# A change to a kernel

A Trainium2 kernel in raw Bass. Each change is traced through the code before it is run; then its result is given, and at the end why.

## The inputs

From the reference program:

~~~python
kernel_name = 'mk_recurrent_d1_jaxref_r8_d2db1f'
~~~

The reference program's inputs, by name, type and shape:

~~~text
L0_attn_hidden_states: float32 [2, 1024, 512]
L0_attn_w_attn: float32 [512, 1536]
L0_attn_b_attn: float32 [1536]
L0_attn_w_proj: float32 [512, 512]
L0_attn_b_proj: float32 [512]
L0_ffn_gate: float32 [8, 16]
L0_ffn_kernel: float32 [512, 512]
L0_ffn_bias: float32 [512]
L0_ffn_lora_A: float32 [16, 32, 512]
L0_ffn_lora_B: float32 [16, 512, 32]
L0_ffn_lora_A_shared: float32 [32, 512]
L0_ffn_lora_B_shared: float32 [512, 32]
~~~

## The kernel

This version passes the check below. Parts that the changes do not touch are left out, as marked.

~~~python
from contextlib import ExitStack
import concourse.bass as bass
from concourse import mybir
F32 = mybir.dt.float32
BF16 = mybir.dt.bfloat16
F16 = mybir.dt.float16
I32 = mybir.dt.int32
ALU = mybir.AluOpType
AX = mybir.AxisListType
ACT = mybir.ActivationFunctionType
P = 128
BATCH, SEQ, HID = 2, 1024, 512
TOK = BATCH * SEQ
HEADS = 32
HD = HID // HEADS
KT = HID // P
HG = 4
DT_HEADS = P // HD
DTS = HEADS // DT_HEADS
STEPS = 4
CH = 512
CHUNKS = SEQ // CH
QT = SEQ // P
CT = CH // P
PIECES = 3
HALF = 64
PAIRS = HG // 2
PROD = 3 * HD
ALIBI0 = PROD
NEGMAX0 = PROD + PIECES
ROWS_MAX = NEGMAX0
ROWS_ALL = NEGMAX0 + 2
Q_PIECES = [0, 0, 1]
K_PIECES = [0, 1, 0]
STACKED = 16 * 2 * (2 * len(Q_PIECES) + 1)
NEGROWS = 16 * 2
NEG_UNIT = 2.0 ** 6
TWICE = {1.0: float.fromhex('0x1.0078p-7'), NEG_UNIT: float.fromhex('0x1.00a8p+41')}
QK_TOP = 2.0 ** 7
QK_CAP = 2.0
SCALE = 1.0 / HD
NEG = -3.0e38
EPS = 1e-5
HALVES = 2
PASSES = [(0, 0), (0, 1), (1, 0)]
X_SCALE = 2.0 ** 11
W_SCALE = 2.0 ** 14
EXPONENT = 0x7F800000
SMALLEST = 1e-18
VC = 2 * HD
LORAS, RANK, GROUPS = 16, 32, 8
GTOK = TOK // GROUPS
NR = LORAS * RANK
RC = 2 * RANK
UNITS = [(c, kb) for c in range(CHUNKS) for kb in range(CT * (c + 1))]
NU = len(UNITS)
SLOTS = 8
ROW = [t % 2 * (QT // 2) + t // 2 for t in range(QT)]
def slots(t, at):
    return ROW[t] * SLOTS + at
FILLS = [(((4, 0, 4),), slots(4, 0)), (((0, 0, 1), (2, 0, 3)), slots(0, 7)), (((5, 0, 4),), slots(5, 2)),
         (((1, 0, 2), (3, 0, 2)), slots(1, 6)), (((6, 0, 4),), slots(6, 3)), (((4, 4, 1), (6, 4, 3)), slots(4, 7)),
         (((7, 0, 4),), slots(7, 0)), (((3, 2, 2), (5, 4, 2)), slots(3, 6)), (((7, 4, 4),), slots(7, 4))]
MAXES = [(2 * pair + half, f) for pair in range(PAIRS) for f in range(len(FILLS)) for half in range(2)]
NM = len(MAXES)
PER_UNIT = NM // NU
HALF_U, HALF_M = NU // 2, NM // 2
RING, GATE_RING = 3, 4
QUARTER = CH // 2
PER_FFN = 4
GATE_ORDER = [4 * i + t for i in range(TOK // P // 4) for t in (0, 2, 1, 3)]
FIRST_MAXES = [(0, i) for i in range(NM)] + [(1, i) for i in range(HALF_M)]
PARTS = [(dt, b, 0, CHUNKS, DT_HEADS) for dt in range(DTS) for b in range(BATCH)][:-1]\
    + [(DTS - 1, BATCH - 1, 1, 1, HG), (DTS - 1, BATCH - 1, 0, 1, DT_HEADS)]
LAST = len(PARTS) - 1
ROUND_ODD = LAST - 1
LINKS = 3
NT = TOK // P
QK_AT = (3, 7)
NEG_AT = -(-NM // PER_FFN)
INVERSE_AT, NORMAL_AT = (CT, 2), (7, 5)
LAST_AT = {ROUND_ODD: (1, 5), LAST: (6, 9)}
WP_AT = 13
AHEAD, BY_ACT, BUFFERS = 14, 9, 5
THIRDS = range(KT - 1)
def firsts(i):
    return [(i, k) for k in THIRDS]
PROJ_AT = {(1, 0): firsts(0), (1, 2): firsts(1), (1, 4): firsts(2), (1, 6): firsts(3),
           (2, 0): firsts(4), (2, 2): firsts(5), (2, 4): firsts(6), (2, 6): firsts(7), (2, 8): firsts(8),
           (2, 9): [(0, 3)], (2, 10): [(1, 3)], (2, 11): [(2, 3)], (3, 0): [(3, 3)]}
for n in range(1, 10, 2):
    i = 9 + n // 2
    PROJ_AT[3, n], PROJ_AT[3, n + 1] = firsts(i)[:2], firsts(i)[2:]
for i in range(4, QT):
    PROJ_AT[3, 2 * (i - 3)].append((i, KT - 1))
ADD_ORDER = (*range(10), 14, 10, 15, 11, 12, 13)
END_POOL = (8, 9, 10, 11, 13)
def added_with(i):
    return ADD_ORDER.index(i) + 1
FILL = {0: ("qk", 0), 2: ("qk", 1), 4: ("qk", 2), 6: ("qk", 3), 7: ("neg",), 8: ("v",), 10: ("v",)}
WEIGHTS_AT = 3
EMPTY = {n + 1: what for n, what in FILL.items()}
def width(n):
    c, kb = UNITS[n]
    return CH - max(0, kb - CT * c) * P
def diagonal(n):
    c, kb = UNITS[n]
    return kb >= CT * c
def count_of(n):
    return 2 * PER_UNIT // 3 * (1 + n % 2)
def maxes_of(n, near, far):
    at = sum(map(count_of, range(n % HALF_U)))
    if n < HALF_U:
        return [(1, HALF_M + at + i) for i in range(0, count_of(n), 2)] if near else []
    return [(2, at + i) for i in range(0, count_of(n), 2)] if far else []
def rows_of(half, n):
    return slice(half * HALF, half * HALF + n)
class Plan:
    def __init__(self, trip, u):
        last = trip == DTS - 1
        after = STEPS - 1 - u if last else STEPS
        self.near, self.far = after >= 1, after >= 2
        self.qk = after >= 3
        self.v = {8: (6 + u, 1)} if trip == 0 and u < 2 else {8: (4 * (u % 2), 2), 10: (4 * (u % 2) + 2, 2)} if after >= 2 else {}
        self.neg = after >= 1
class Tally:
    def __init__(self, n=0):
        self.n = n
    def add(self, k=1):
        self.n += k
        return self.n
def attention_and_gate(nc, x, w_qk, w_v, b_qk, b_v, w_proj, b_proj, gate, w_ffn, b_ffn, lora_a, lora_b,
                       lora_as, lora_bs, ident_d, ident16_d, identb_d, mask_d, maskb_d, alibi_d, pick_d, ones_d, out):
    ctx = ExitStack()
    with ctx:
        def sb(name, shape, dt):
            return ctx.enter_context(nc.sbuf_tensor(name, shape, dt))
        def sem(name):
            return ctx.enter_context(nc.semaphore(name))
        sums_d = nc.dram_tensor("sums_d", [HEADS, TOK], F32, kind="Internal").ap()
        inv_d = nc.dram_tensor("inv_d", [HEADS, TOK], F32, kind="Internal").ap()
        alibi16_d = nc.dram_tensor("alibi16_d", [HEADS // HG, 2, PIECES, PAIRS * SEQ], F16, kind="Internal").ap()
        g_d = nc.dram_tensor("g_d", [TOK, HID], F32, kind="Internal").ap()
        xs = sb("xs", [P, HALVES, KT, TOK], F16)
        att = sb("att", [P, KT, TOK], F32)
        qks = [sb(f"qks{i}", [P, 2, PAIRS, SEQ], F16) for i in range(STEPS)]
        sc = [sb(f"sc{i}", [P, 2 * PAIRS, SEQ], F16) for i in range(STEPS)]
        va = [sb(f"va{b}", [P, QT, DT_HEADS, VC], F32) for b in range(BATCH)]
        probs = [sb(f"probs{i}", [P, HG, CH], F32) for i in range(3)]
# ... lines 150 to 158 left out
        inverse_p = sb("inverse_p", [P, 6], F32)
        scale = sb("scale", [P, 6], F32)
        back = sb("back", [P, 6], F32)
        back_proj = sb("back_proj", [P, 1], F32)
        bvs = sb("bvs", [P, KT], F32)
        ratio = sb("ratio", [P, 1], F32)
        ident16 = sb("ident16", [P, P], F16)
# ... lines 166 to 194 left out
        def pb(name, shape):
            return ctx.enter_context(nc.psum_tensor(name, shape, F32))
# ... lines 197 to 262 left out
        s_invb = sem("s_invb")
        s_am = sem("s_am")
        s_as = sem("s_as")
# ... lines 266 to 289 left out
        def f32view(t):
            return t[:, :, :].rearrange("p a b -> p (a b)").bitcast(F32)
        def q_of(u, half, rows, pair, lo, hi):
            return qks[u][rows_of(half, rows), 0, pair, lo:hi]
        def k_of(u, half, rows, pair, lo, hi):
            return qks[u][rows_of(half, rows), 1, pair, lo:hi]
# ... lines 296 to 321 left out
        invb = [f32view(sc[0])[:, b * SEQ:(b + 1) * SEQ] for b in range(BATCH)]
# ... lines 323 to 335 left out
        def dt_of(trip, ahead):
            return trip + ahead // STEPS
        def part_before(trip, u):
            return 2 * trip + u // 2 - 1 if u % 2 == 0 and (trip or u) else None
        def pieces_at(p):
            dt, b, c, chunks, _ = PARTS[p]
            t = invb[b][:, c * CH:(c + chunks) * CH].rearrange("p (c n) -> p c n", n=CH)
            return t, atp[:, dt, b, c:c + chunks, 0, :], atp[:, dt, b, c:c + chunks, 1, :], bvs[:, dt:dt + 1]
        def tile_of(t, i):
            return t[i // 4][:, i % 4, :]
        def repeated(a, at, n):
            return bass.AP(tensor=a.tensor, offset=a.offset, ap=[*a.ap[:at], [0, n], *a.ap[at:]])
        max_banks, misc_banks, scale_banks = [], [], []
        miscs_of_vector = []
        ahead_banks, last_banks = {}, {}
        def row(a):
            return bass.AP(tensor=a.tensor, offset=a.offset, ap=[[0, P], [1, HID]])
        @block.sync
        def _(sp):
            def load_x(i, lo, hi, sem):
                sp.dma_start(xin[i][:, lo:hi, :],
                             x[(4 * i + lo) * P:(4 * i + hi) * P, :].rearrange("(t p) d -> p t d", p=P)).then_inc(sem, 16)
            def load_wqk(g, dt):
                sp.dma_start(wqk[g][:, :, :], w_qk[bass.ds(dt * 2 + g, 1)].rearrange("g (k p) n -> p (g k) n", p=P))\
                  .then_inc(s_w[g], 16)
                sp.dma_start(bqk[g][:, :], b_qk[bass.ds(dt * 2 + g, 1)].rearrange("g p -> p g"),
                             allow_slow_non_contiguous=True).then_inc(s_w[g], 16)
            def load_wv(dt):
                sp.dma_start(wv[:, :, :], w_v.rearrange("(k p) n -> p k n", p=P)[:, :, bass.ds(dt * P, P)])\
                  .then_inc(s_wv, 16)
# ... lines 366 to 368 left out
            sp.dma_start(ident16[:, :], ident16_d).then_inc(s_ident, 16)
            sp.dma_start(watt[:, 0:4 * SEQ], w_qk.rearrange("g (k a) n -> (g k) (a n)", k=P // (2 * DTS))).then_inc(s_watt[0], 16)
            sp.dma_start(watt[:, 4 * SEQ:6 * SEQ], w_v.rearrange("(p a) n -> p (a n)", p=P)).then_inc(s_watt[1], 16)
            sp.dma_start(bqk_all[:, :], b_qk).then_inc(s_bqk, 16)
            load_x(1, 0, 4, s_x[1])
            sp.dma_start(alibi_in, alibi_d.rearrange("g a (h n) -> (g a h) n", n=SEQ)).then_inc(s_alibi, 16)
            load_wqk(0, 0)
            load_wv(0)
# ... lines 377 to 415 left out
            def neg_rows(trip, ahead):
                u = ahead % STEPS
                negs.add()
                sp.wait_ge(s_negT, negs.n)
                for half in range(2):
                    to, src = half * HALF + NEGMAX0, half * HALVES * PAIRS * QT
                    sp.dma_start(qks[u][to:to + HALVES, 0, :, :],
                                 negmaxT[src:src + HALVES * PAIRS * QT, :]).then_inc(s_negrows, 16)
            def store_raw(trip, u, c):
                accs.add()
                dt = dt_of(trip, u)
                g, b = u % 2, u // 2
                sp.wait_ge(s_acc_free, accs.n + 1)
                at = b * SEQ + c * CH
                sp.dma_start(att[g * 64:(g + 1) * 64, bass.ds(dt, 1), at:at + CH],
                             raw[c][0:P:2, :]).then_inc(s_raw[c], 16)
                sp.dma_start(sums_d[bass.ds(dt * DT_HEADS + g * HG, HG), at:at + CH],
                             raw[c][1:P:VC, :]).then_inc(s_raw[c], 16)
            sp.wait_ge(s_unit, 1)
# ... lines 435 to 454 left out
            vs.add(4)
            for c in range(CHUNKS):
                sp.sem_inc(s_raw[c], 32)
            def stretches(t, p):
                dt, b, c, chunks, heads = PARTS[p]
                at = b * SEQ + c * CH
                return t[dt * DT_HEADS:dt * DT_HEADS + heads, at:at + chunks * CH]\
                    .rearrange("h (a n) -> h a n", n=32 * chunks)
            def sums_in(p):
                dt, b, c, chunks, heads = PARTS[p]
                for k in range(c, c + chunks):
                    sp.wait_ge(s_raw[k], 32 * (1 + STEPS * dt + 2 * b + heads // HG))
                sp.dma_start(sums[p], stretches(sums_d, p)).then_inc(s_sums, 16)
            def store_inverses(p):
                sp.wait_ge(s_inv, p + 1)
                sp.dma_start(stretches(inv_d, p), inv[p]).then_inc(s_invst, 16)
            def inverses(p):
                sp.wait_ge(s_invst, 16 * (p + 1))
                dt, b, c, chunks, heads = PARTS[p]
                if dt:
                    sp.wait_ge(s_athi, 2 * (dt - 1) + b + 1)
                    sp.wait_ge(s_atlo, 2 * (dt - 1) + b + 1)
                src = inv_d[dt * DT_HEADS:dt * DT_HEADS + heads, b * SEQ + c * CH:b * SEQ + (c + chunks) * CH]
                sp.dma_start(invb[b][0:heads * HD, c * CH:(c + chunks) * CH],
                             bass.AP(tensor=src.tensor, offset=src.offset,
                                     ap=[[TOK, heads], [0, HD], [1, chunks * CH]])).then_inc(s_invb, 16)
            def load_four(to, src, i):
                sp.dma_start(to[i], src[i * 4 * P:(i + 1) * 4 * P, :].rearrange("(t p) d -> p t d", p=P)).then_inc(s_xg[i], 16)
            def outputs(lo, hi):
                for i in range(lo, hi):
                    pooled = sum(j <= i for j in END_POOL)
                    if i in END_POOL:
                        sp.wait_ge(s_res_pool, pooled)
                    else:
                        sp.wait_ge(s_res, i + 1 - pooled)
                    sp.dma_start(out[i * P:(i + 1) * P, :], xt[i // 4][:, i % 4, :]).then_inc(s_out, 16)
            def early_loads(trip, u):
                if trip < DTS - 1 and u < 2:
                    load_wqk(u, trip + 1)
                if trip < DTS - 1 and u == 2:
                    sp.wait_ge(s_wlo, 4 + 3 * trip)
                    load_wv(trip + 1)
            def step(trip, u, last):
                plan = Plan(trip, u)
                p = part_before(trip, u)
                vs.add(len(plan.v))
                if p is not None:
                    sums_in(p)
                if last and u == 2:
# ... lines 504 to 517 left out
                store_raw(trip, u, 0)
                if p is not None and not (last and u == 2):
                    store_inverses(p)
                    inverses(p)
                if plan.neg:
                    neg_rows(trip, u + 1)
                def next_weights():
                    early_loads(trip + (u + 1) // STEPS, (u + 1) % STEPS)
# ... lines 526 to 554 left out
        def _(pe):
# ... lines 556 to 569 left out
            def in_row(n, i):
                pe.wait_ge(s_col, 2 * i + 1)
                pe.transpose(at_all[i][0:n, 0:P], largest[:, 0:n], ident[:, :]).then_inc(s_row, 1)
            def on_all(n, i):
                pe.wait_ge(s_col, 2 * i + 2)
                pe.matmul(at_all[i][:, P:P + n], onesf[0:n, :], diag[0:n, 0:n], start=True, stop=True).then_inc(s_row, 1)
            def lora_prep(between):
                uses = Tally()
                def bank():
                    if uses.n >= 4:
                        pe.wait_ge(s_le, uses.n - 3)
                    uses.add()
                    return ring[(uses.n - 1) % 4]
# ... lines 583 to 625 left out
            def next_bank(banks, freed, tally, again=False):
                bank = turn.n % banks_now.n
                if users[bank]:
                    before, count = users[bank]
                    pe.wait_ge(before, count)
                banks.append(bank)
                users[bank] = (freed, tally.add())
                if not again:
                    turn.add()
                return fillp[bank]
            at_part = []
            def misc_bank(first, freed, tally, again=False):
                if first:
                    at_part[:] = [next_bank(misc_banks, freed, tally, again)]
                return at_part[0]
# ... lines 641 to 667 left out
            def max_pair(trip, ahead, i):
                u = ahead % STEPS
                h, f = MAXES[i]
                pair = h // 2
                if i == 0:
                    stacked.add(STACKED)
                    pe.wait_ge(s_stack, stacked.n)
                to = [next_bank(max_banks, s_mx_free, maxed) for half in range(2)]
                runs, _ = FILLS[f]
                at = 0
                for t, first, segments in runs:
                    w = segments * P
                    own = first + segments - 1 == t
                    last = at + w == CH
                    for half in range(2):
                        m = pe.matmul(to[half][:, at:at + w], q_of(u, half, ROWS_MAX, pair, t * P, (t + 1) * P),
                                      k_of(u, half, ROWS_MAX, pair, first * P, first * P + w), start=True,
                                      stop=not own)
                        if last and not own:
                            m.then_inc(s_mx, 1)
                    at += w
                    if own:
                        for e in range(2):
                            lo = at - P + e * HALF
                            for half in range(2):
                                rows = rows_of(half, HALF)
                                m = pe.matmul(to[half][:, lo:lo + HALF], maskb[rows, e, :],
                                              identb[rows, e, e * HALF:(e + 1) * HALF], start=False, stop=(e == 1))
                                if last and e == 1:
                                    m.then_inc(s_mx, 1)
            def neg_part(trip, again=False):
                bank = misc_bank(True, s_negT, negTs, again)
                negd.add()
                pe.wait_ge(s_neg, negd.n)
                m = pe.matmul(bank[0:HALVES * HG * QT, 0:P],
                              negmax[:, :, :, :].rearrange("p a b t -> p (a b t)"),
                              ident16[:, :], start=True, stop=True)
                m.then_inc(s_misc, 1)
# ... lines 706 to 725 left out
            def pv_part(trip, u, n):
# ... lines 727 to 731 left out
                if kb == 0:
                    chunks.add()
                    pe.wait_ge(s_acc_free, chunks.n)
                for h in range(HG):
                    m = pe.matmul(accp[VC * h:VC * (h + 1), CH - w:CH], va[b][:, kb, g * HG + h, :],
# ... lines 737 to 740 left out
            def qk_all(ahead, c):
                for k in range(KT):
                    qk_part(0, ahead, c * CH, CH, k)
            def v_all(half):
                for t in range(4):
                    v_part(0, 0, 4 * half, t, 4)
# ... lines 747 to 779 left out
            for i in range(NT):
# ... lines 781 to 793 left out
                if i % 2:
                    for n in (i - 1, i):
                        g, at = GATE_ORDER[n] // 2, GATE_ORDER[n] % 2 * P
                        rows = rows_of(g % 2, RC)
                        pe.matmul(ring[n % 4], axT[rows, g // 2 * GTOK + at:g // 2 * GTOK + at + P], bcat[rows, g // 2, :],
                                  start=False, stop=True).then_inc(s_ff, 1)
                if i in QK_AT:
                    qk_all(2, QK_AT.index(i))
# ... lines 802 to 819 left out
            def fill(trip, u, n, plan, part):
                what, *at = FILL.get(n, ("",))
                if what == "qk" and plan.qk and part < 2:
                    for k in range(KT // 2 * part, KT // 2 * (part + 1)):
                        qk_part(trip, u + 3, at[0] * QUARTER, QUARTER, k)
                if what == "v" and n in plan.v and part < plan.v[n][1]:
                    v_part(trip, (u // 2 + 1) % 2, plan.v[n][0], part, plan.v[n][1])
                if what == "neg" and plan.neg and part == 2:
                    neg_part(trip, not plan.far)
            def projected(i, k):
                to = (ahead_banks if i < AHEAD and k < KT - 1 else last_banks)[i]
                b, c = i // QT, i % QT // CT
                at = i % CT * P
                first = KT - 1 if i < AHEAD and k == KT - 1 else 0
                last = KT - 2 if i < AHEAD and k < KT - 1 else KT - 1
                for wa, xa in PASSES:
                    m = pe.matmul(to[:, :], atp[:, k, b, c, xa, at:at + P], wpp[wa][:, k, :],
                                  start=(k == first and (wa, xa) == PASSES[0]),
                                  stop=(k == last and (wa, xa) == PASSES[-1]))
# ... lines 839 to 842 left out
            def split_parts(n):
                pe.wait_ge(s_athi, n)
                pe.wait_ge(s_atlo, n)
# ... lines 846 to 856 left out
                    ahead_banks[i] = next_bank([], s_part_dve, Tally(i - BY_ACT))
                elif k == KT - 1:
                    last_banks[i] = next_bank([], s_y, Tally(i))
                projected(i, k)
            def step(trip, u, last):
                plan = Plan(trip, u)
                for n in range(NU):
                    todo = maxes_of(n, plan.near, plan.far)
                    def scores(pair):
                        if n < NU - 1:
                            score_part(trip, u, n + 1, pair)
                        elif plan.neg:
                            score_part(trip, (u + 1) % STEPS, 0, pair)
                    def maxes():
                        if todo:
                            ahead, i = todo.pop(0)
                            max_pair(trip, u + ahead, i)
                    scores(0)
                    if n % 2:
                        maxes()
                    fill(trip, u, n, plan, 0)
                    fill(trip, u, n, plan, 1)
                    if last:
                        for i, k in PROJ_AT.get((u, n), ()):
                            in_ring(i, k)
                    scores(1)
                    if n % 2 == 0:
                        maxes()
                    pv_part(trip, u, n)
                    maxes()
                    fill(trip, u, n, plan, 2)
            for trip in range(DTS - 1):
                for u in range(STEPS):
                    step(trip, u, False)
            for u in range(STEPS):
                step(DTS - 1, u, True)
            def all_of(*parts):
                for i, k in parts:
                    projected(i, k)
            split_parts(2 * DTS)
            for i in (8, 9):
                in_ring(i, KT - 1)
            pe.wait_ge(s_acc_free, chunks.n + 1)
            for t in range(CT):
                m = pe.matmul(accp[:, t * HG:(t + 1) * HG], raw[CHUNKS - 1][:, t * P:(t + 1) * P], ident[:, 1:P:VC],
                              start=True, stop=True)
            m.then_inc(s_sel, 1)
            in_ring(10, KT - 1)
# ... lines 905 to 908 left out
            pe.wait_ge(s_selinv, 2)
            for t in range(CT):
                m = pe.matmul(accp[HALF:P, t * P:(t + 1) * P], inv_rows[:, t, :], ident[:, :], start=True, stop=True)
            m.then_inc(s_spread, 1)
            all_of(*firsts(14), (15, 0))
# ... lines 914 to 919 left out
        def _(act):
            def roots(i):
                act.wait_ge(s_var, i + 1)
                act.activation(std[:, :], meanvar[:, :, 1], ACT.Sqrt, scale=1 / X_SCALE ** 2).then_inc(s_std, 1)
            def first_pieces(i):
                for t in range(4):
                    act.wait_ge(s_xn, 4 * i + t + 1)
                    act.activation(xp[i][:, 0, t, :], xin[i][:, t, :], ACT.Copy).then_inc(s_xhi, 1)
            scalings = Tally()
            def weights_out(trip, pieces_t, whole, weight_scale, s, count):
                flat = whole[:, :, :].rearrange("p k n -> p (k n)")
                act.wait_ge(s, count)
                act.activation(flat, flat, ACT.Identity, scale=weight_scale).then_inc(s_wscaled, 1)
                scalings.add()
                act.wait_ge(s_wscaled, scalings.n)
                act.activation(pieces_t[:, 0].rearrange("p k n -> p (k n)"), flat, ACT.Copy).then_inc(s_whi, 1)
            def gates():
                act.wait_ge(s_lora, 16 * 9)
                for block in range(P // RANK):
                    rows = slice(block * RANK, (block + 1) * RANK)
                    m = act.activation(gatep[rows, :].rearrange("p (k g) -> p k g", g=GROUPS),
                                       gateall[rows, :].rearrange("p (g k b) -> p k g b", k=KT, b=P // RANK)[:, :, :, block],
                                       ACT.Copy)
                m.then_inc(s_gsel, 1)
            def transposed(i, then=None):
                for t in range(4):
                    if t == 2 and then:
                        then()
                    n = 4 * i + t
                    act.wait_ge(s_xt, n + 1)
                    act.activation(xs[:, :, :, n * P:(n + 1) * P].rearrange("p a k n -> p (a k) n"),
                                   ring[n % 4].bitcast(F16).rearrange("p (b m) -> p b m", m=P), ACT.Copy)\
                       .then_inc(s_xte, 1)
# ... lines 953 to 957 left out
            def misc_full(trip):
                miscs.add()
                act.wait_ge(s_misc, miscs.n)
                return fillp[misc_banks[miscs.n - 1]]
            def qk_out(trip, ahead, lo, n):
                g = ahead % 2
                if lo == 0 and splits.n:
                    act.wait_ge(s_lo, splits.n)
                bank = misc_full(trip)
                act.activation(qk[:, lo:lo + n], bank[:, 0:n], ACT.Identity, bias=bqk[g][:, 0:1], scale=qk_back[:, 0:1])\
                   .then_inc(s_hi, 1)
                if lo + n == SEQ:
                    splits.add(CHUNKS)
            def v_out(trip, b, tt, n):
                bank = misc_full(trip)
                act.activation(va[b][:, tt:tt + n, :, :].rearrange("p t h (d e) -> p (t h d) e", e=2)[:, :, 0],
                               bank[:, 0:n * P], ACT.Identity, scale=back[:, 1:2]).then_inc(s_v, 1)
            def neg_out(trip):
                bank = misc_full(trip)
                if negs.n:
                    act.wait_ge(s_negrows, negs.n)
                act.activation(negmaxT[:, :], bank[0:HALVES * HG * QT, 0:P], ACT.Copy).then_inc(s_negT, 1)
                negs.add(NEGROWS)
# ... lines 981 to 983 left out
            def wqk_out(trip, g):
                wloads[g].add(32)
                weights_out(trip, wqks[g], wqk[g], scale[:, 1:2], s_w[g], wloads[g].n)
                scaled = bqk[g][:, 0:1]
                act.activation(scaled, scaled, ACT.Copy, scale=qk_scale[:, 0:1]).then_inc(s_bscaled, 1)
                bscales.add()
                act.wait_ge(s_bscaled, bscales.n)
            def wv_out(trip):
                vloads.add(16)
                weights_out(trip, wvs, wv, scale[:, 1:2], s_wv, vloads.n)
# ... lines 994 to 1017 left out
            for i in range(4):
                act.wait_ge(s_ax, i + 1)
                act.activation(axT[:, i * GTOK:(i + 1) * GTOK], ring[i][:, 0:GTOK], ACT.Identity,
                               scale=ratio[:, :]).then_inc(s_axe, 1)
            act.sem_inc(s_exp, 2)
            for i in range(NT):
# ... lines 1024 to 1034 left out
            def empty(trip, u, n, plan):
                what, *at = EMPTY.get(n, ("",))
                if what == "qk" and plan.qk:
                    qk_out(trip, u + 3, at[0] * QUARTER, QUARTER)
                if what == "neg" and plan.neg:
                    neg_out(trip)
                if what == "v" and n - 1 in plan.v:
                    v_out(trip, (u // 2 + 1) % 2, *plan.v[n - 1])
            def part_out(i):
                act.wait_ge(s_ahead, i + 1)
                if i >= BUFFERS:
                    act.wait_ge(s_added, added_with(i - BUFFERS))
                act.activation(ahead_t[i % BUFFERS], ahead_banks[i][:, :], ACT.Identity, scale=back_proj[:, 0:1])\
                   .then_inc(s_part_act, 1)
            def step(trip, u, last):
                plan = Plan(trip, u)
                for n in range(NU):
# ... lines 1052 to 1054 left out
                    for pair in range(2):
# ... lines 1056 to 1058 left out
                        act.activation(buf[:, 2 * pair:2 * pair + 2, 0:w], stp[i % 2][:, :, 0:w], ACT.Exp,
                                       scale=exp_scale[:, 0:1]).then_inc(s_exp, 1)
                        if pair == 0 and n == WEIGHTS_AT and not last and u < 2:
                            wqk_out(trip, u)
# ... lines 1063 to 1078 left out
            for u in range(STEPS):
                step(DTS - 1, u, True)
            act.wait_ge(s_am, LAST + 2)
            t, hi, lo, bias = pieces_at(ROUND_ODD)
            act.activation(hi, t, ACT.Identity, bias=bias).then_inc(s_endhi, 1)
        @block.vector
        def _(dve):
            larges = Tally()
            def link_large():
                larges.add()
                dve.wait_ge(s_large, larges.n)
            def largest_to(col, t, parts=P):
                dve.tensor_reduce(largest[0:parts, col:col + 1], t, AX.X, ALU.max, apply_absolute_value=True)\
                   .then_inc(s_large, 1)
                link_large()
            def over_all(n, i, meanwhile=lambda half: None):
                dve.sem_inc(s_col, 1)
                meanwhile(0)
                over_row(n, i)
                meanwhile(1)
                dve.wait_ge(s_row, 2 * i + 2)
            def over_row(n, i):
                dve.wait_ge(s_row, 2 * i + 1)
                dve.tensor_reduce(largest[0:n, 7:8], at_all[i][0:n, 0:P], AX.X, ALU.max).then_inc(s_large, 1)
                link_large()
                dve.tensor_scalar(diag[0:n, 0:n], ident[0:n, 0:n], largest[0:n, 7:8], None, ALU.mult).then_inc(s_col, 1)
# ... lines 1105 to 1139 left out
            def moments(i, tiles):
                for t in tiles:
                    if t == 0:
                        dve.wait_ge(s_x[i], 16)
                    if i == 0 and t == 2:
                        dve.wait_ge(s_x[4], 16)
                    dve.bn_stats(stats[:, t, :], xin[i][:, t, :]).then_inc(s_stats, 1)
# ... lines 1147 to 1202 left out
            def bank():
                uses.add()
                dve.wait_ge(s_lp, uses.n)
                return ring[(uses.n - 1) % 4]
            def pieces_of(to_hi, to_lo, what, hi_again):
                dve.tensor_scalar(to_hi, what, scale[:, 3:4], None, ALU.mult).then_inc(s_large, 1)
                link_large()
                return dve.scalar_tensor_tensor(out=to_lo, in0=what, scalar=scale[:, 3:4], in1=hi_again,
                                                op0=ALU.mult, op1=ALU.subtract)
# ... lines 1212 to 1231 left out
            def max_part(trip, i):
                h, f = MAXES[i]
                bank = fillp[max_banks[maxed.n]]
                maxed.add()
                dve.wait_ge(s_mx, maxed.n)
                at = (h % 2 * PAIRS + h // 2) * QT * SLOTS + FILLS[f][1]
                dve.tensor_reduce(tops[:, at:at + CT], bank[:, :].rearrange("p (s n) -> p s n", n=P), AX.X, ALU.max)\
                   .then_inc(s_mx_free, 1)
            def neg_part(trip, link):
                if link == 0:
                    dve.wait_ge(s_mx_free, maxed.n)
                    if negs.n:
                        dve.wait_ge(s_negT, negs.n)
                    negs.add()
                    rows = tops[:, :].rearrange("p (h r t s) -> p h r t s", h=HG, r=2, s=SLOTS)
                    for r in range(2):
                        ins = dve.tensor_reduce(top[:, :].rearrange("p (h t r) -> p h t r", h=HG, r=2)[:, :, :, r],
                                                rows[:, :, r], AX.X, ALU.max)
                else:
                    dve.wait_ge(s_top, links.n)
                both = [t[:, :].rearrange("p (a b) -> p a b", a=2) for t in (top,)]\
                    + [negmax[:, :, a * PAIRS:(a + 1) * PAIRS, :].rearrange("p a b c -> p a (b c)") for a in range(HALVES)]
                if link == 1:
                    ins = dve.tensor_scalar(both[1], both[0], -1 / NEG_UNIT, None, ALU.mult)
                if link < LINKS - 1:
                    ins.then_inc(s_top, 1)
                    links.add()
                else:
                    dve.scalar_tensor_tensor(out=both[2], in0=both[0], scalar=-1 / NEG_UNIT, in1=both[1],
                                             op0=ALU.mult, op1=ALU.subtract).then_inc(s_neg, 1)
            def acc_out(trip, c):
                pvs.add(CT * (c + 1))
                dve.wait_ge(s_pv, pvs.n + 3)
                if c == 0:
                    rawd.add(32)
                dve.wait_ge(s_raw[c], rawd.n)
                dve.tensor_copy(raw[c][:, :], accp[:, :]).then_inc(s_acc_free, 1)
# ... lines 1269 to 1271 left out
            def z_out(i):
                dve.wait_ge(s_ff, i + 1)
                if i >= 2:
                    dve.wait_ge(s_g, i - 1)
                dve.scalar_tensor_tensor(out=z_t[i % 2][:, :], in0=ring[i % 4], scalar=back[:, 2:3], in1=bfb[:, :],
                                         op0=ALU.mult, op1=ALU.add).then_inc(s_z, 1)
            for i in range(NT):
                for j in range(PER_FFN):
                    if todo:
                        max_part(0, todo.pop(0)[1])
                    if len(todo) == len(FIRST_MAXES) - NM and not negs.n:
                        for link in range(LINKS):
                            neg_part(0, link)
# ... lines 1285 to 1299 left out
            dve.sem_inc(s_acc_free, 1)
            dve.wait_ge(s_bound, 1)
            scales(5, 6)
            dve.wait_ge(s_scale, 3)
            dve.tensor_scalar(back_proj[:, :], power[:, 4:5], power[:, 5:6], 1 / W_SCALE ** 2, ALU.mult, ALU.mult)\
                .then_inc(s_large, 1)
            link_large()
            for (tt, n), count in zip(((0, CT), (CT, 2)), miscs_of_vector):
                dve.wait_ge(s_misc, count)
                dve.tensor_scalar(va[1][:, tt:tt + n, :, :].rearrange("p t h (d e) -> p (t h d) e", e=2)[:, :, 0],
                                  fillp[misc_banks[count - 1]][:, 0:n * P], back[:, 1:2], None, ALU.mult).then_inc(s_v, 1)
            dve.wait_ge(s_g, NT)
            def step(trip, u, last):
                plan = Plan(trip, u)
                for n in range(NU):
                    if n == CT:
                        acc_out(trip, 0)
                    todo = maxes_of(n, plan.near, plan.far)
                    for j in range(count_of(n)):
                        if plan.neg and n == HALF_U:
                            for link in (0, 1) if j == 0 else (2,) if j == 1 else ():
                                neg_part(trip, link)
                        if todo:
                            max_part(trip, todo[j // 2][1] + j % 2)
                    p = part_before(trip, u)
                    if p is not None and n == INVERSE_AT[last and u == 2]:
                        inverse(p)
                    if p is not None and n == NORMAL_AT[last and u == 2]:
                        normalise(p)
                    if last and u == 3:
                        for p, (first, second) in LAST_AT.items():
                            if n == first:
                                inverse(p)
                            if n == second:
                                normalise(p)
                    if last:
                        for i, k in PROJ_AT.get((u, n), ()):
                            if k == KT - 1:
                                proj_out(i)
                            if k == KT - 2 and i >= BY_ACT:
                                part_out(i)
                acc_out(trip, 1)
            def inverse(p):
                dve.wait_ge(s_sums, 16 * (p + 1))
                dve.reciprocal(inv[p], sums[p]).then_inc(s_inv, 1)
            def normalise(p):
                dt, b, c, chunks, heads = PARTS[p]
                part = slice(c * CH, (c + chunks) * CH)
                rows = slice(0, heads * HD)
                dve.wait_ge(s_invb, 16 * (p + 1))
                to = invb[b][rows, part]
                dve.scalar_tensor_tensor(out=to, in0=att[rows, dt, b * SEQ + part.start:b * SEQ + part.stop],
                                         scalar=scale[rows, 4:5], in1=to, op0=ALU.mult, op1=ALU.mult).then_inc(s_am, 1)
            def part_out(i):
                dve.wait_ge(s_ahead, i + 1)
                dve.wait_ge(s_added, added_with(i - BUFFERS))
                dve.scalar_tensor_tensor(out=ahead_t[i % BUFFERS], in0=ahead_banks[i][:, :], scalar=back_proj[:, 0:1],
                                         in1=bfb[:, :], op0=ALU.mult, op1=ALU.add).then_inc(s_part_dve, 1)
            def proj_y(i):
                dve.wait_ge(s_op, i + 1)
                y = tile_of(gt, i)
                dve.wait_ge(s_added, added_with(i))
                dve.scalar_tensor_tensor(out=y, in0=last_banks[i][:, :], scalar=back_proj[:, 0:1], in1=y,
                                         op0=ALU.mult, op1=ALU.mult).then_inc(s_y, 1)
            def proj_add(i):
                dve.wait_ge(s_y, i + 1)
                dve.tensor_tensor(tile_of(xt, i), tile_of(gt, i), tile_of(xt, i), ALU.add).then_inc(s_res, 1)
            def proj_out(i):
                proj_y(i)
                if i not in END_POOL:
                    proj_add(i)
            for trip in range(DTS - 1):
# ... lines 1372 to 1377 left out
            dve.wait_ge(s_sel, 1)
            dve.reciprocal(inv_end[:, :], accp[:, 0:CT * HG]).then_inc(s_selinv, 1)
            dve.wait_ge(s_selinv, 1)
            dve.tensor_copy(inv_rows[:, :, :].rearrange("p t (h d) -> p (t h) d", d=HD), repeated(inv_end[:, :], 2, HD))\
# ... lines 1382 to 1386 left out
            dve.scalar_tensor_tensor(out=invb[BATCH - 1][half, CH:SEQ], in0=att[half, DTS - 1, at:at + CH],
                                     scalar=scale[half, 4:5], in1=accp[half, :], op0=ALU.mult, op1=ALU.mult).then_inc(s_am, 1)
            proj_y(11)
            t, hi, lo, bias = pieces_at(ROUND_ODD)
# ... lines 1391 to 1395 left out
        def _(pool):
            hi = Tally()
            mids = Tally()
            stacked = Tally()
            def split(trip, fills):
                for c in range(CHUNKS):
                    part = slice(c * CH, (c + 1) * CH)
                    hi.add(fills)
                    pool.wait_ge(s_hi, hi.n)
                    if c == 0 and stacked.n:
                        pool.wait_ge(s_stack, stacked.n)
                    pool.tensor_copy(pieces[:, 0, part], qk[:, part]).then_inc(s_mid, 1)
                    mids.add()
                    pool.wait_ge(s_mid, mids.n)
                    pool.tensor_tensor(pieces[:, 1, part], qk[:, part], pieces[:, 0, part], ALU.subtract).then_inc(s_lo, 1)
                stacked.add(STACKED)
            his = Tally()
            def last_pieces(i):
                for t in range(4):
                    pool.wait_ge(s_xhi, 4 * i + t + 1)
                    pool.tensor_tensor(xp[i][:, 1, t, :], xin[i][:, t, :], xp[i][:, 0, t, :], ALU.subtract)\
                        .then_inc(s_xlo, 1)
            def weights_split(trip, pieces_t, whole):
                his.add()
                pool.wait_ge(s_whi, his.n)
                flat = [t.rearrange("p k n -> p (k n)") for t in (whole[:, :, :], pieces_t[:, 0], pieces_t[:, 1])]
                pool.tensor_tensor(flat[2], flat[0], flat[1], ALU.subtract).then_inc(s_wlo, 1)
            def constant_rows(u):
                for a, value in enumerate((1.0, NEG_UNIT)):
                    words = qks[u][:, a, :, :].rearrange("p h n -> p (h n)").bitcast(F32)
                    pool.memset(words, TWICE[value]).then_inc(s_ones, 1)
            def lora_picks():
                pool.wait_ge(s_gsel, 1)
                pool.wait_ge(s_xlo, NT)
                pool.tensor_tensor(gsel.rearrange("p (g r) -> p g r", r=RANK), repeated(pick, 1, KT * GROUPS),
                                   repeated(gatep, 2, RANK), ALU.mult).then_inc(s_gsel, 1)
            pool.memset(va[0][:, :, :, :].rearrange("p t h (d e) -> p (t h d) e", e=2)[:, :, 1], 1.0).then_inc(s_fixed, 1)
            pool.memset(tops[:, :], NEG).then_inc(s_fixed, 1)
            constant_rows(0)
            constant_rows(1)
            last_pieces(0)
            weights_split(0, wqks[0], wqk[0])
            weights_split(0, wvs, wv)
            last_pieces(1)
            weights_split(0, wqks[1], wqk[1])
            last_pieces(2)
            last_pieces(3)
            lora_picks()
            split(0, 1)
            weights_split(0, wfs, wf)
            pool.wait_ge(s_xt, NT)
            constant_rows(2)
            constant_rows(3)
            split(0, 1)
            split(0, 1)
            parts = Tally()
            def pieces_of_part(p):
                dt, b, c, chunks, _ = PARTS[p]
                parts.add()
                pool.wait_ge(s_am, p + 1)
                t = invb[b][:, c * CH:(c + chunks) * CH]
                pool.tensor_scalar(t, t, bvs[:, dt:dt + 1], None, ALU.add).then_inc(s_as, 1)
                pool.wait_ge(s_as, parts.n)
                by_chunk = t.rearrange("p (c n) -> p c n", n=CH)
                hi, lo = (atp[:, dt, b, c:c + chunks, a, :] for a in range(HALVES))
                pool.tensor_copy(hi, by_chunk).then_inc(s_athi, 1)
                pool.wait_ge(s_athi, parts.n)
                pool.tensor_tensor(lo, by_chunk, hi, ALU.subtract).then_inc(s_atlo, 1)
            steps = Tally()
            def link_step():
                steps.add()
                pool.wait_ge(s_steps, steps.n)
            def add_ahead(i):
                t, g, to = ahead_t[i % BUFFERS], tile_of(gt, i), tile_of(xt, i)
                if i in (0, 4, 8, 14):
                    pool.wait_ge(s_xg[i // 4], 32)
                if i == 0:
                    pool.wait_ge(s_bp, 16)
                if i < BY_ACT:
                    pool.wait_ge(s_part_act, i + 1)
                    pool.tensor_tensor(t, t, bfb[:, :], ALU.add).then_inc(s_steps, 1)
                    link_step()
                    pool.tensor_tensor(t, t, g, ALU.mult).then_inc(s_steps, 1)
                elif i < AHEAD:
                    pool.wait_ge(s_part_dve, i + 1 - BY_ACT)
                    pool.tensor_tensor(t, t, g, ALU.mult).then_inc(s_steps, 1)
                else:
                    pool.wait_ge(s_added, added_with(i - BUFFERS))
                    pool.tensor_tensor(t, bfb[:, :], g, ALU.mult).then_inc(s_steps, 1)
                link_step()
                pool.tensor_tensor(to, to, t, ALU.add).then_inc(s_added, 1)
            def split_proj():
                whole, hi, lo = (t.rearrange("p k o -> p (k o)") for t in (wp, *wpp))
                pool.wait_ge(s_scale, 3)
                pool.tensor_scalar(whole, whole, scale[:, 5:6], None, ALU.mult).then_inc(s_wps, 1)
                pool.wait_ge(s_wps, 1)
                pool.tensor_copy(hi, whole).then_inc(s_wphi, 1)
                pool.wait_ge(s_wphi, 1)
                pool.tensor_tensor(lo, whole, hi, ALU.subtract).then_inc(s_wpp, 1)
            def step(trip, u, last):
                if not last and u < 2:
                    weights_split(trip, wqks[u], wqk[u])
                if not last and u == 2:
                    weights_split(trip, wvs, wv)
                if Plan(trip, u).qk:
                    split(trip, 2)
                if trip == 0 and u == 0:
                    split_proj()
                if last and u == 2:
                    add_ahead(4)
                if part_before(trip, u) is not None:
                    pieces_of_part(part_before(trip, u))
                if last and u:
                    for i in ((0, 1, 2, 3), (5, 6, 7, 8), (9, 14, 10, 15, 11))[u - 1]:
                        add_ahead(i)
            for trip in range(DTS - 1):
                for u in range(STEPS):
                    step(trip, u, False)
            for u in range(STEPS):
                step(DTS - 1, u, True)
            pieces_of_part(LAST)
            for i in (12, 13):
                add_ahead(i)
            for i in END_POOL:
                pool.wait_ge(s_y, i + 1)
                pool.tensor_tensor(tile_of(xt, i), tile_of(gt, i), tile_of(xt, i), ALU.add).then_inc(s_res_pool, 1)
_INS = ["L0_attn_hidden_states", "L0_attn_w_attn", "L0_attn_b_attn", "L0_attn_w_proj", "L0_attn_b_proj",
        "L0_ffn_gate", "L0_ffn_kernel", "L0_ffn_bias", "L0_ffn_lora_A", "L0_ffn_lora_B",
        "L0_ffn_lora_A_shared", "L0_ffn_lora_B_shared"]
def _constants():
# ... lines 1526 to 1531 left out
    slopes = (np.float32(2 ** (-2 ** (-(5 - 3)))) ** np.arange(1, HEADS + 1, dtype=np.float32)).astype(np.float32)
    term = (slopes[:, None] * np.arange(SEQ, dtype=np.float32)[None, :] / np.float32(SCALE)).astype(np.float32)
    parts = []
    for _ in range(PIECES):
        part = term.astype(bf)
        parts.append(part)
        term = term - part.astype(np.float32)
    alibi = np.stack(parts, 1).reshape(HEADS // HG, HG, PIECES, SEQ).transpose(0, 2, 1, 3)
    pick = np.tile(np.eye(RANK, dtype=np.float32), (P // RANK, 1))
    return {"c_ident": ident, "c_ident16": ident.astype(np.float16), "c_identb": ident.astype(bf), "c_mask": mask, "c_maskb": maskb,
            "c_alibi": np.ascontiguousarray(alibi.reshape(HEADS // HG, PIECES, HG * SEQ)), "c_pick": pick, "c_ones": np.ones((2 * PIECES, HG, SEQ), bf)}
def _by_group(w, b):
    import numpy as np
    w = w.reshape(HID, 3, HEADS // HG, HG, HD)
    b = b.reshape(3, HEADS // HG, HG, HD)
    return {"w_qk": np.ascontiguousarray(w[:, :2].transpose(2, 0, 1, 4, 3).reshape(HEADS // HG, HID, P)),
            "b_qk": np.ascontiguousarray(b[:2].transpose(1, 0, 3, 2).reshape(HEADS // HG, P)),
            "w_v": np.ascontiguousarray(w[:, 2].reshape(HID, HID)),
            "b_v": np.ascontiguousarray(b[2].reshape(KT, P).T)}
def kernel(**inputs):
# ... lines 1552 to 1559 left out
    args = {name: nc.dram_tensor(name, a.shape, mybir.dt.from_np(a.dtype), kind="ExternalInput").ap()
            for name, a in arrays.items()}
    out = nc.dram_tensor("out", [TOK, HID], F32, kind="ExternalOutput").ap()
# ... lines 1563 to 1569 left out
~~~

## The check

Each version is built for the chip and then run in the instruction-level simulator with its race detector on. The run must end, and the outputs must be finite and agree with the reference within bounds. A version can fail by a data race, a semaphore race, a deadlock, NaN or inf, wrong values, a read of memory that it has not written, or a refusal by the build. The simulator fills memory that was never written with NaN and refuses most reads of bytes that still belong to an earlier tile.

## Change 1, to the kernel above

~~~diff
--- before.py
+++ after.py
@@ -63,7 +63,6 @@
          (((7, 0, 4),), slots(7, 0)), (((3, 2, 2), (5, 4, 2)), slots(3, 6)), (((7, 4, 4),), slots(7, 4))]
 MAXES = [(2 * pair + half, f) for pair in range(PAIRS) for f in range(len(FILLS)) for half in range(2)]
 NM = len(MAXES)
-PER_UNIT = NM // NU
 HALF_U, HALF_M = NU // 2, NM // 2
 RING, GATE_RING = 3, 4
 QUARTER = CH // 2
@@ -78,7 +77,7 @@
 NT = TOK // P
 QK_AT = (3, 7)
 NEG_AT = -(-NM // PER_FFN)
-INVERSE_AT, NORMAL_AT = (CT, 2), (7, 5)
+INVERSE_AT, NORMAL_AT = (CT, 2), 5
 LAST_AT = {ROUND_ODD: (1, 5), LAST: (6, 9)}
 WP_AT = 13
 AHEAD, BY_ACT, BUFFERS = 14, 9, 5
@@ -106,13 +105,14 @@
 def diagonal(n):
     c, kb = UNITS[n]
     return kb >= CT * c
-def count_of(n):
-    return 2 * PER_UNIT // 3 * (1 + n % 2)
+PAIRS_OF = (1, 2, 1, 2, 1, 2, 1, 1, 2, 2, 1, 2)
 def maxes_of(n, near, far):
-    at = sum(map(count_of, range(n % HALF_U)))
-    if n < HALF_U:
-        return [(1, HALF_M + at + i) for i in range(0, count_of(n), 2)] if near else []
-    return [(2, at + i) for i in range(0, count_of(n), 2)] if far else []
+    half = n // HALF_U
+    at = 2 * sum(PAIRS_OF[half * HALF_U:n])
+    fills = range(at, at + 2 * PAIRS_OF[n], 2)
+    if half == 0:
+        return [(1, HALF_M + i) for i in fills] if near else []
+    return [(2, i) for i in fills] if far else []
 def rows_of(half, n):
     return slice(half * HALF, half * HALF + n)
 class Plan:
@@ -872,7 +872,7 @@
                             ahead, i = todo.pop(0)
                             max_pair(trip, u + ahead, i)
                     scores(0)
-                    if n % 2:
+                    if n % 2 or PAIRS_OF[n] == 2:
                         maxes()
                     fill(trip, u, n, plan, 0)
                     fill(trip, u, n, plan, 1)
@@ -1315,7 +1315,7 @@
                     if n == CT:
                         acc_out(trip, 0)
                     todo = maxes_of(n, plan.near, plan.far)
-                    for j in range(count_of(n)):
+                    for j in range(2 * PAIRS_OF[n]):
                         if plan.neg and n == HALF_U:
                             for link in (0, 1) if j == 0 else (2,) if j == 1 else ():
                                 neg_part(trip, link)
@@ -1324,7 +1324,7 @@
                     p = part_before(trip, u)
                     if p is not None and n == INVERSE_AT[last and u == 2]:
                         inverse(p)
-                    if p is not None and n == NORMAL_AT[last and u == 2]:
+                    if last and u == 2 and n == NORMAL_AT:
                         normalise(p)
                     if last and u == 3:
                         for p, (first, second) in LAST_AT.items():
@@ -1449,12 +1449,20 @@
             split(0, 1)
             split(0, 1)
             parts = Tally()
-            def pieces_of_part(p):
+            def product_of_part(p):
+                dt, b, c, chunks, _ = PARTS[p]
+                pool.wait_ge(s_invb, 16 * (p + 1))
+                t, at = invb[b][:, c * CH:(c + chunks) * CH], b * SEQ + c * CH
+                pool.tensor_tensor(t, t, att[:, dt, at:at + chunks * CH], ALU.mult).then_inc(s_am, 1)
+            def pieces_of_part(p, scaled=True):
                 dt, b, c, chunks, _ = PARTS[p]
                 parts.add()
                 pool.wait_ge(s_am, p + 1)
                 t = invb[b][:, c * CH:(c + chunks) * CH]
-                pool.tensor_scalar(t, t, bvs[:, dt:dt + 1], None, ALU.add).then_inc(s_as, 1)
+                if scaled:
+                    pool.tensor_scalar(t, t, bvs[:, dt:dt + 1], None, ALU.add).then_inc(s_as, 1)
+                else:
+                    pool.tensor_scalar(t, t, scale[:, 4:5], bvs[:, dt:dt + 1], ALU.mult, ALU.add).then_inc(s_as, 1)
                 pool.wait_ge(s_as, parts.n)
                 by_chunk = t.rearrange("p (c n) -> p c n", n=CH)
                 hi, lo = (atp[:, dt, b, c:c + chunks, a, :] for a in range(HALVES))
@@ -1503,8 +1511,11 @@
                     split_proj()
                 if last and u == 2:
                     add_ahead(4)
-                if part_before(trip, u) is not None:
-                    pieces_of_part(part_before(trip, u))
+                p = part_before(trip, u)
+                if p is not None and not (last and u == 2):
+                    product_of_part(p)
+                if p is not None:
+                    pieces_of_part(p, last and u == 2)
                 if last and u:
                     for i in ((0, 1, 2, 3), (5, 6, 7, 8), (9, 14, 10, 15, 11))[u - 1]:
                         add_ahead(i)
~~~

### Trace

1. The hunks in order.
- `PER_UNIT` is removed, and `NORMAL_AT` becomes the integer 5.
- `count_of` becomes `PAIRS_OF`. `maxes_of` is rewritten, which moves PE maxima among the `fillp` banks.
- The PE `step` has a new condition for the first `maxes()`.
- The DVE `step` has a new loop count, and `normalise` now runs only for the last trip's u=2.
- Pool gains `product_of_part`, which reads `att`, rewrites `invb`, waits on `s_invb` and increments `s_am`. `pieces_of_part` gains a form that reads `scale[:, 4:5]`.

2. Counts. `FILLS` has 9 entries, so `NM`=36. `UNITS` has 4+8=12 entries, so `HALF_U`=6 and `HALF_M`=18. The old counts were 2,4,2,4,2,4 per half. The new first half, 1+2+1+2+1+2=9 pairs, gives the same 18. The new second half, 1+1+2+2+1+2=9, gives 18 as well. Starts in the second half are 0,2,4,8,12,14, ending at 18. For n=0 the near index is 18; for n=5 it is 32 and 34. Every index is covered once, and `FIRST_MAXES` still primes 36+18. No printed line uses `PER_UNIT` or `count_of` any longer.

3. Does PE issue every listed pair? n=6: one pair, popped after `scores(1)`. n=7: one pair, popped first; the last call finds nothing. n=8: even with two pairs, popped before the fills and after `scores(1)`. n=9 and n=11: popped first and after PV. n=10: one pair in the middle. All are issued, in index order, and DVE consumes `todo[j // 2][1] + j % 2` in that same order. At n=6 the DVE loop has j=0,1, so the three negation links still run.

4. Could the bank ring deadlock at n=8? Taking `RING`=3 as the ring size (`banks_now` is not printed), n=7 ends with the negation bank, the first pair at n=8 takes the other two, and the v fill wraps onto the negation bank. It waits for `s_negT` from ACT's `neg_out` in unit 8. ACT's exponentials for unit 8 need scores issued at PE n=7. The second pair reuses banks that DVE frees at n=8 with j=0,1. At n=9 the first pair wraps onto the v bank, freed by `v_out` in unit 9, whose scores PE issued in n=8. There is no cycle. In the last trip PE issues projections at n=8 only for u=2 and u=3, where `far` is false, so no maxima mix in.

5. Operands of the product. `t` is `[128, 1024]` for parts 0..5, and `att[:, dt, at:at+1024]` matches. Both are fp32 in SBUF, legal for Pool. The two pointer scalars of the new `tensor_scalar` are fp32. Is `scale[:, 4:5]` written? Pool passed `pool.wait_ge(s_scale, 3)` in `split_proj` at step (0,0), before part 0 at (0,2). The body of `scales` is left out; the third increment follows `scales(5, 6)`, the last column range. Old arithmetic was (att·scale)·inv+b; the new one is (inv·att)·scale+b. That regroups one multiply, leaving at most fp32 rounding differences.

6. Who orders `att` before Pool? `sums_in` waits for `s_raw[k]` at 32*(1+4dt+2b+2), the full count of both stores. The chain then runs `s_sums`, `s_inv`, `s_invst`, `s_invb`, and Pool waits on the last. Later stores target another `dt`. The next DMA into `invb[b]` waits on `s_athi` and `s_atlo` at 2*(dt-1)+b+1, after all Pool use of the previous contents. The in-place product is followed by `pool.wait_ge(s_am, p + 1)`, which also covers Pool's read of its own result.

7. `s_am` now has two incrementing engines. Pool gives parts 0..5, while DVE gives 6, 7, 8 and the final product, total 10, matching `LAST + 2`. Could DVE's part 6 arrive before Pool's part 5? DVE runs it at (3,2), n=5. PE places `firsts(5)` at n=2. The maxima at n=3 take four ring banks and so wait for that bank's release. The release is ACT's `part_out(5)`, which waits for `s_added` 1, from Pool's `add_ahead(0)` after part 5. DVE's maxima at n=3 wait on `s_mx`. Thus part 5's increment precedes part 6's. This uses `in_ring`'s bank entry for i<9, whose line is left out, together with the printed `s_part_act` increment.

8. The removed block also removed DVE's wait on `s_invb` for parts 0..5. Can `inverse(p+1)` overwrite an `inv` buffer still being stored, if buffers are shared? It waits for `s_sums`, whose DMA SP issues after `inverses(p)` waited for `s_invst` 16*(p+1). That is ordered.

9. Can DMA p+1 increment `s_invb` while Pool waits for 16*(p+1)? As the Trainium skill's DMA page warns, two DMAs in flight on one semaphore can meet a wait with a mixture. Middle case, part p at step s-2: Pool then runs `split` at s-1 and increments `s_lo`. ACT's `qk_out` at step s, n=1, waits on that, and its `s_hi` releases the bank that PE needs for the maxima at n=1. DVE needs those before `inverse(p+1)` at n=4. That is ordered for every step with `plan.qk`, through (3,0).

10. The remaining case is p=5 at (3,0) against p=6 at (3,2). There `inverse(6)` runs at n=2, earlier than the chain of step 7, and Pool has no later split at (3,1). SP's printed wait is `s_athi` and `s_atlo` at 5, which covers only part 4. An order could come from the `split_parts` waits inside `in_ring` at (1,0) or (2,0), or from SP's special branch for u=2. Both are left out. The printed lines neither prove nor refute the order, so it stays an open risk of a semaphore race.

11. Weighing. The schedule of maxima, shapes, scaling and both buffer hazards close. The riskiest access is Pool's in-place product on `invb`, closed by `pool.wait_ge(s_invb, 16 * (p + 1))` and SP's wait on `s_atlo`. The only fault candidate is the mixed `s_invb` count between parts 5 and 6, whose deciding lines are not printed. The forecast is a pass, with a semaphore race as the main alternative.

Verdict before the run: it passes the check (chance of passing: 58 in 100).

### Result

The version failed with a semaphore race.

~~~text
SemaphoreRace: SP (I-563) increments semaphore 169:s_invb from 96 to 112 and is not ordered after Pool (I-12164)'s wait for it >= 96, which can be met by SP (I-521) (incremented it to 96) and also by this update: on hardware the wait may pass after either.
~~~

## Trying a fix

Step 10 named this fault: SP's part 6 increment of s_invb, 96 to 112, lacks an order after Pool's part 5 wait for 96. Waiting on s_am at p in `inverses` supplies it, and orders DVE's part 6 s_am increment too.

~~~diff
--- before.py
+++ after.py
@@ -471,4 +471,6 @@
             def inverses(p):
                 sp.wait_ge(s_invst, 16 * (p + 1))
+                if p:
+                    sp.wait_ge(s_am, p)
                 dt, b, c, chunks, heads = PARTS[p]
                 if dt:
~~~

Pool increments s_am to 6 only after its wait for 96, so the load of part 6 now follows that wait. Each later s_am increment needs the load issued behind SP's new wait, so that wait is unambiguous. Pool's part 5 product needs nothing SP issues for part 6, so a deadlock is unlikely. The left-out branch for u=2 likely calls `inverses`; a bypass there, or an aliasing fault hidden so far, is the remaining risk. A pass is likely. Chance of passing: 85 in 100.

The patched version passed the check.

The run confirms that the patched version passes the check; it was not run on a chip. The wait closes the race but adds more order than needed: for this race, a wait for part 5's own `s_invb` increment before the load of part 6 would be enough by the rule below, though that version was not run. It gives up the freedom of that load into `invb[0]` to overlap Pool's product on `invb[1]`. Step 7 had already ordered DVE's part 6 increment, as far as its reading of the left-out bank entry in `in_ring` holds. The left-out branch's use of `inverses` was a guess.

## Why change 1 failed

An increment that a `>=` wait on a DMA semaphore does not count must be ordered after that wait, or after the increments that it counted. The hazard behind this is the mixed count on the Trainium skill's DMA page. Before the change, DVE's queue gave the order: `normalise(5)` at (3,0), n=7, held the wait and ran before `inverse(6)`, which the later store and load need.

The trace in hindsight. Step 10 found the exact pair and the right SP values. Step 11 then discounted it: "The forecast is a pass, with a semaphore race as the main alternative." It left room for some wait elsewhere to supply the order. It also called Pool's in-place product closed by `pool.wait_ge(s_invb, 16 * (p + 1))`, which for part 5 is false, since that is the wait that, by the race report, a mixed count can pass.

The printed `PROJ_AT` weakens that hope. Before `inverse(6)` at u=2, n=2, the projections are tiles 0 to 5, all with b=0. Tile 8, the first with b=1 and so the first to need part 5, comes at (2, 8). Step 10's idea that `in_ring` at (1,0) or (2,0) could order part 5 through `split_parts` therefore had no need behind it.

Step 8 listed the removed `s_invb` wait but asked only about the `inv` buffers, not what the wait had ordered on the semaphore. Step 9's chain through `split` holds up to part 4 and rightly stops there, since `Plan(3, 1).qk` is false.

Two smaller statements were wrong, without bearing on the result. Step 1 says that `normalise` runs only for the last trip's u=2, but the `LAST_AT` loop still calls it for parts 7 and 8 at u=3, as step 7 counts. Step 6 says that later stores target another `dt`; after a part with b=0, the next stores have the same `dt` and are disjoint because they write the columns of b=1.

To carry over. When a wait on a DMA semaphore moves from one engine to another, check for every part, the last ones above all, that the next DMA's increment of that semaphore is still ordered after the moved wait or after the increments that it counts. An order that came through the old engine's queue goes with it.
